# A change to a kernel

A Trainium2 kernel in raw Bass. Each change is traced through the code before it is run; then its result is given, and at the end why.

## The inputs

From the reference program:

~~~python
kernel_name = 'mk_macaron_d1_jaxref_r8_3cca5e'
_drawn_inputs = setup_inputs
def setup_inputs(seed: int=0):
    np.random.seed(seed)
    _w = jnp.asarray
    def _L0_attn_setup():
        import jax, jax.numpy as jnp
        import numpy as np
        N_HEAD = 16
        D_K = 64
        D_V = 64
        EMBED = 128
        BATCH = 4
        SEQ = 256
        key = jax.random.key(seed)
        ks = jax.random.split(key, 12)
        s = lambda d: 1.0 / np.sqrt(d)
        u = lambda k, shape, d: jax.random.uniform(k, shape, jnp.float32, -s(d), s(d))
        return {'z': jax.random.normal(ks[0], (BATCH, SEQ, EMBED), jnp.float32), 'wq': u(ks[1], (EMBED, D_K), D_K), 'wk': u(ks[2], (EMBED, D_K), D_K), 'wv': u(ks[3], (EMBED, D_V), D_V), 'fcq_w': u(ks[4], (D_K, N_HEAD * D_K), D_K), 'fcq_b': u(ks[5], (N_HEAD * D_K,), N_HEAD * D_K), 'fck_w': u(ks[6], (D_K, N_HEAD * D_K), D_K), 'fck_b': u(ks[7], (N_HEAD * D_K,), N_HEAD * D_K), 'fcv_w': u(ks[8], (D_V, N_HEAD * D_V), D_V), 'fcv_b': u(ks[9], (N_HEAD * D_V,), N_HEAD * D_V), 'fco_w': u(ks[10], (N_HEAD * D_V, EMBED), EMBED), 'fco_b': u(ks[11], (EMBED,), EMBED)}
    _L0_attn_in = _L0_attn_setup()
    def _L0_ffn_setup():
        import jax, jax.numpy as jnp
        import numpy as np
        DIM = 128
        HIDDEN = 384
        SCALE = 1.0 / 127.0
        def _dequant(w_int, dtype):
            return w_int.astype(dtype) * jnp.asarray(SCALE, dtype)
        key = jax.random.key(seed)
        k_x, k_g, k_u, k_d = jax.random.split(key, 4)
        x = jax.random.normal(k_x, (4, 256, DIM), dtype=jnp.float32)
        w_gate = jax.random.randint(k_g, (HIDDEN, DIM), -127, 128, dtype=jnp.int32)
        w_up = jax.random.randint(k_u, (HIDDEN, DIM), -127, 128, dtype=jnp.int32)
        w_down = jax.random.randint(k_d, (DIM, HIDDEN), -127, 128, dtype=jnp.int32)
        return {'x': x, 'w_gate': w_gate, 'w_up': w_up, 'w_down': w_down}
    _L0_ffn_in = _L0_ffn_setup()
    _d = {'L0_attn_z': _L0_attn_in['z'], 'L0_attn_wq': _L0_attn_in['wq'], 'L0_attn_wk': _L0_attn_in['wk'], 'L0_attn_wv': _L0_attn_in['wv'], 'L0_attn_fcq_w': _L0_attn_in['fcq_w'], 'L0_attn_fcq_b': _L0_attn_in['fcq_b'], 'L0_attn_fck_w': _L0_attn_in['fck_w'], 'L0_attn_fck_b': _L0_attn_in['fck_b'], 'L0_attn_fcv_w': _L0_attn_in['fcv_w'], 'L0_attn_fcv_b': _L0_attn_in['fcv_b'], 'L0_attn_fco_w': _L0_attn_in['fco_w'], 'L0_attn_fco_b': _L0_attn_in['fco_b'], 'L0_ffn_w_gate': _L0_ffn_in['w_gate'], 'L0_ffn_w_up': _L0_ffn_in['w_up'], 'L0_ffn_w_down': _L0_ffn_in['w_down']}
    _x0 = _d['L0_attn_z']
    _d['L0_attn_z'] = jax.random.normal(jax.random.fold_in(jax.random.key(seed), 1), (1, 2048, 128), dtype=_x0.dtype)
    del _x0
    return _d
def setup_inputs(seed=0):
    import zlib
    import numpy as np
    out = dict(_drawn_inputs(seed))
    spreads = {}
    factors = {'L0_attn_wq': 8.0,
     'L0_attn_wk': 8.0,
     'L0_attn_wv': 8.0,
     'L0_attn_fcq_w': 8.0,
     'L0_attn_fcq_b': 8.0,
     'L0_attn_fck_w': 8.0,
     'L0_attn_fck_b': 200.0,
     'L0_attn_fcv_w': 8.0,
     'L0_attn_fcv_b': 64.0,
     'L0_attn_fco_w': 8.0,
     'L0_attn_fco_b': 200.0}
    for name, (base, spread) in spreads.items():
        noise = np.random.default_rng([zlib.crc32(name.encode()), seed]).standard_normal(out[name].shape)
        drawn = base * np.exp(spread * noise) if base else spread * noise
        out[name] = jnp.asarray(drawn.astype(out[name].dtype))
    for name, factor in factors.items():
        out[name] = (out[name] * factor).astype(out[name].dtype)
    return out
~~~

## The kernel

This version passes the check below.

~~~python
from contextlib import ExitStack
import concourse.bass as bass
from concourse import mybir
F32 = mybir.dt.float32
F32R = mybir.dt.float32r
F16 = mybir.dt.float16
I32 = mybir.dt.int32
ALU = mybir.AluOpType
ACT = mybir.ActivationFunctionType
AXX = mybir.AxisListType.X
P = 128
SEQ, EMBED, HIDDEN = 2048, 128, 384
HEADS, DK = 16, 64
EPS = 1e-5
SCALE = 1.0 / 127.0
T_RANGE = 4096.0
TILES = SEQ // P
QB = 512
NQB = SEQ // QB
TPB = QB // P
KPS = 2
SPB = TILES // KPS
HC = HIDDEN // P
G_ALL = HEADS * NQB
STEPS = G_ALL * SPB
AHEAD = 2
LAG = 3
PAIR = 2 * NQB * SPB
FIRST = 6
ROUNDS = HEADS // 2 - 1
RING = 4
FFN_ORDER = [("T", 0), ("T", 1), ("H", 0), ("T", 2), ("H", 1), ("D", 0), ("T", 3), ("H", 2), ("D", 1),
             ("H", 3), ("D", 2), ("D", 3)]
PROJECTIONS = {(0, 2): ("k", 0), (0, 7): ("k", 1), (1, 2): ("k", 2), (1, 4): ("k", 3), (1, 7): ("q", 0),
               (2, 2): ("q", 1), (2, 7): ("q", 2), (3, 2): ("q", 3)}
def side_jobs(t):
    g, j = divmod(t, SPB)
    h, b = divmod(g, NQB)
    jobs = []
    if j == 1 and g + 1 < G_ALL:
        jobs.append(("maxima", g + 1, 0))
    if (b, j) in PROJECTIONS and h + 1 < HEADS:
        what, i = PROJECTIONS[b, j]
        jobs.append((what, h + 1, i))
    if j == LAG and g >= 1:
        jobs.append(("sums", g - 1, 0))
    if j == LAG + 2 and g >= 1:
        jobs.append(("out", g - 1, 0))
    return jobs
def has_scores(t):
    return t < STEPS
def has_product(t):
    return LAG <= t < STEPS + LAG
def has_maxima(t):
    return t < STEPS - AHEAD * SPB
JOBS_PER_PAIR = sum(2 + len(side_jobs(PAIR + t)) for t in range(PAIR))
def jobs_through(t, job):
    before = sum(2 * has_maxima(u) + len(side_jobs(u)) for u in range(t))
    return before + has_maxima(t) + [what for what, _, _ in side_jobs(t)].index(job) + 1
assert JOBS_PER_PAIR % 2 == 0
CHAIN_PER_PAIR = 2 * (NQB + NQB) + 2 * (2 * NQB)
class Turn:
    def __init__(self, local, turn, absolute):
        self.local = local
        self.turn = turn
        self.absolute = absolute
    def value(self, n, per_pair):
        return n if self.turn is None else self.turn * per_pair + n
    def t(self, offset=0):
        return self.value(self.local + offset, PAIR)
def run_steps(engine, step):
    for n in range(FIRST):
        step(Turn(n, None, n))
    with engine.Fori(0, ROUNDS) as turn:
        for n in range(FIRST, FIRST + PAIR):
            step(Turn(n, turn, n + PAIR))
    for n in range(ROUNDS * PAIR + FIRST, STEPS + SPB):
        step(Turn(n, None, n))
class Count:
    def __init__(self, per_pair):
        self.n = 0
        self.per_pair = per_pair
        self.entered = None
    def add(self, at):
        if at.turn is not None and self.entered is None:
            self.entered = self.n
        if at.turn is None and self.entered is not None:
            assert self.n == self.entered + self.per_pair, (self.n, self.entered, self.per_pair)
            self.n = self.entered + ROUNDS * self.per_pair
            self.entered = None
        self.n += 1
    def count(self, at):
        if at.turn is None and self.entered is not None:
            return self.entered + ROUNDS * self.per_pair
        return self.n
    def value(self, at, n=None):
        return at.value(self.n if n is None else n, self.per_pair)
def build(nc, z, wq, wk, wv, fcq_w, fcq_b, fck_w, fck_b, fcv_w, fcv_b, fco_w, fco_b, w_gate, w_up, w_down,
          out):
    ctx = ExitStack()
    with ctx:
        def sb(name, shape, dt=F32):
            return ctx.enter_context(nc.sbuf_tensor(name, shape, dt))
        def sem(name):
            return ctx.enter_context(nc.semaphore(name))
        X = sb("X", [P, TILES, EMBED])
        XN = sb("XN", [P, TILES, EMBED])
        XT = sb("XT", [P, SEQ])
        OUT = XN
        stats = sb("stats", [P, TILES, 6])
        meanvar = sb("meanvar", [P, TILES, 2])
        std = sb("std", [P, TILES])
        rstd = sb("rstd", [P, TILES])
        ident = sb("ident", [P, P])
        ones = sb("ones", [P, P])
        ones16 = sb("ones16", [P, 32], F16)
        quarter = sb("quarter", [P, 2])
        epsc = sb("epsc", [P, 1])
        w_int = sb("w_int", [P, 3, HIDDEN], I32)
        w_deq = sb("w_deq", [P, 3, HIDDEN])
        w_t = sb("w_t", [P, 3, HIDDEN])
        work = sb("work", [P, 2 * HC * QB])
        hT = work[:, :].rearrange("p (r c q) -> p r c q", r=2, c=HC)
        Pf = work[:, 0:2 * KPS * QB].rearrange("p (r n) -> p r n", r=2)
        sg = sb("sg", [P, 2, QB])
        w_in = sb("w_in", [P, 3, 2, DK])
        fqk = sb("fqk", [P, 2 * HEADS * DK])
        fq, fk = (fqk[:, i * HEADS * DK:(i + 1) * HEADS * DK].rearrange("p (h d) -> p h d", h=HEADS)
                  for i in range(2))
        Pl = fqk[:, :].bitcast(F16).rearrange("p (r n) -> p r n", r=RING)
        fv = sb("fv", [DK, HEADS * DK])
        fvT = sb("fvT", [P, HEADS // 2, 2, DK])
        fo_u = sb("fo_u", [P, HEADS // 2 * EMBED])
        fo = fo_u[:, :].rearrange("p (c e) -> p c e", e=EMBED)
        U, sums = fo_u[:, 0:QB], fo_u[:, QB:2 * QB]
        b_rows = sb("b_rows", [HEADS, 4, DK])
        bv_rows = sb("bv_rows", [HEADS // 2, P])
        bo_row = sb("bo_row", [1, EMBED])
        bqk = sb("bqk", [P, HEADS, 2])
        bh = sb("bh", [P, 2])
        bv = sb("bv", [P, HEADS // 2])
        W4 = sb("W4", [P, HEADS, 4, DK], F32R)
        Wh = sb("Wh", [P, 4, 2, DK], F32R)
        TQ = sb("TQ", [P, SEQ], F32R)
        TK = sb("TK", [P, SEQ], F32R)
        TV = sb("TV", [P, SEQ])
        TT = sb("TT", [P, TILES, 2, DK], F16)
        amax = sb("amax", [P, 1])
        asafe = sb("asafe", [P, 1])
        arec = sb("arec", [P, 1])
        ascale = sb("ascale", [P, 1])
        aback = sb("aback", [P, 1])
        GG = sb("GG", [P, HEADS * EMBED])
        bout = sb("bout", [P, EMBED])
        KK = [sb(f"KK{i}", [P, SEQ], F32R) for i in range(2)]
        K1 = [sb(f"K1{i}", [P, SEQ], F32R) for i in range(2)]
        QQ = [sb(f"QQ{i}", [P, SEQ], F32R) for i in range(2)]
        QL = [sb(f"QL{i}", [P, SEQ], F32R) for i in range(2)]
        pm = sb("pm", [P, 2, TPB, TILES // TPB])
        nmax = sb("nmax", [P, TPB])
        nm_parts = sb("nm_parts", [P, 2, TPB])
        nm_rows = sb("nm_rows", [2 * TPB, P])
        Ph = sb("Ph", [P, RING, KPS * QB], F16)
        rsum = sb("rsum", [P, TPB])
        banks = ctx.enter_context(nc.psum_tensor("banks", [P, 8, QB], F32))
        S = [banks[:, 0:2, :], banks[:, 2:4, :]]
        UB, SUMB = banks[:, 6, :], banks[:, 7, :]
        JOB_BANKS = [banks[:, 4, :], banks[:, 5, :]]
        gate_banks = [banks[:, 0, :], banks[:, 1, :]]
        up_banks = [banks[:, 2, :], banks[:, 3, :]]
        gen_banks = [banks[:, i, :] for i in range(4, 8)]
        x_in = [sem(f"x_in{i}") for i in range(NQB)]
        wffn_in, watt_in, wfc_in = sem("wffn_in"), sem("watt_in"), sem("wfc_in")
        const_ready = sem("const_ready")
        dve_chain = sem("dve_chain")
        deq_ready = sem("deq_ready")
        stats_ready, std_ready, xn_ready = sem("stats_ready"), sem("std_ready"), sem("xn_ready")
        gen_full, gen_free = sem("gen_full"), sem("gen_free")
        gate_full, silu_ready = sem("gate_full"), sem("silu_ready")
        up_full, h_ready = sem("up_full"), sem("h_ready")
        tv_ready, bout_ready, x_biased = sem("tv_ready"), sem("bout_ready"), sem("x_biased")
        first_max_full, first_max_free = sem("first_max_full"), sem("first_max_free")
        scores_ready, exp_done, lo_ready, product_done = (
            sem("scores_ready"), sem("exp_done"), sem("lo_ready"), sem("product_done"))
        job_full, job_free = sem("job_full"), sem("job_free")
        u_free = sem("u_free")
        nm_ready, nm_rows_ready, nm_written = sem("nm_ready"), sem("nm_rows_ready"), sem("nm_written")
        dve_loop = sem("dve_loop")
        k_hi_written = sem("k_hi_written")
        weights_ready = sem("weights_ready")
        out_ready, stored = sem("out_ready"), sem("stored")
        W_FILLS = 5
        FFN_FILLS = 2 * NQB
        K_EVACUATED = W_FILLS + FFN_FILLS + NQB + 2 * NQB + NQB
        block = ctx.enter_context(nc.Block())
        def write_k_hi(sp, h, emptied, count):
            sp.wait_ge(emptied, count)
            sp.dma_start(K1[h % 2][0:DK, :].bitcast(F32), KK[h % 2][0:DK, :].bitcast(F32)).then_inc(k_hi_written, 16)
        def write_maxima_rows(sp, g, count):
            sp.wait_ge(nm_rows_ready, count)
            ql = QL[g // NQB % 2]
            b = g % NQB
            sp.dma_start(ql[DK:DK + 2, QB * b:QB * (b + 1)].bitcast(F32), nm_rows[:, :]).then_inc(nm_written, 16)
        def n_of(at, g):
            return g if at.turn is None else g - 2 * NQB
        def head_of(at, h):
            return h if at.turn is None else at.turn * 2 + (h - 2)
        def stage_weights(head):
            own = bass.ds(head, 1)
            for twice in range(2):
                nc.vector.tensor_copy(Wh[:, :, twice, :],
                                      W4[:, own, :, :].bitcast(F32).rearrange("p o a d -> p (o a) d"))
            return nc.vector.tensor_copy(bh[:, :], bqk[:, own, :].rearrange("p o a -> p (o a)"))
        def evacuate_k(h, b, full, link_):
            own = slice(QB * b, QB * (b + 1))
            kk = KK[h % 2]
            link_(nc.vector.tensor_scalar(kk[:, own], full, bh[:, 1:2], None, ALU.add))
            return nc.vector.scalar_tensor_tensor(kk[DK:P, own], full[DK:P, :], bh[DK:P, 1:2],
                                                  kk[DK:P, own].bitcast(F32), ALU.add, ALU.subtract)
        def evacuate_q(h, b, full, link_):
            own = slice(QB * b, QB * (b + 1))
            qq, ql = QQ[h % 2], QL[h % 2]
            link_(nc.vector.tensor_scalar(qq[:, own], full, bh[:, 0:1], None, ALU.add))
            return nc.vector.scalar_tensor_tensor(ql[0:DK, own], full[0:DK, :], bh[0:DK, 0:1],
                                                  qq[0:DK, own].bitcast(F32), ALU.add, ALU.subtract)
        def negate_maxima(g, link_):
            link_(nc.vector.tensor_reduce(nmax[:, :], pm[:, g % 2, :, :], AXX, ALU.max, negate=True))
            link_(nc.vector.tensor_copy(nm_parts[:, 0, :].bitcast(F32R), nmax[:, :]))
            return nc.vector.tensor_tensor(nm_parts[:, 1, :].bitcast(F32R), nmax[:, :], nm_parts[:, 0, :],
                                           ALU.subtract)
        @block.sync
        def _(sp):
            z_view = z.rearrange("o (b t p) d -> b p (o t) d", p=P, t=TPB)
            for b in range(NQB):
                sp.dma_start(X[:, TPB * b:TPB * (b + 1), :], z_view[b]).then_inc(x_in[b], 16)
            for i, w in enumerate((wq, wk, wv)):
                for twice in range(2):
                    sp.dma_start(w_in[:, i, twice, :], w).then_inc(watt_in, 16)
            sp.wait_ge(const_ready, 11)
            write_k_hi(sp, 0, gen_free, K_EVACUATED)
            def rows_of_block(g, turn):
                write_maxima_rows(sp, g, g + 1 if turn is None else turn * (2 * NQB) + (g + 1))
                h, b = divmod(g, NQB)
                if b == 2 and h + 1 < HEADS:
                    kb, kj = next(at for at, (what, i) in PROJECTIONS.items() if (what, i) == ("k", NQB - 1))
                    n = jobs_through((h * NQB + kb) * SPB + kj, "k")
                    write_k_hi(sp, h + 1, job_free, n if turn is None else turn * JOBS_PER_PAIR + n)
            rows_of_block(0, None)
            with sp.Fori(0, ROUNDS) as turn:
                for g in range(1, 1 + 2 * NQB):
                    rows_of_block(g, turn)
            for g in range(1 + ROUNDS * 2 * NQB, G_ALL):
                rows_of_block(g, None)
            out_view = out.rearrange("o (b t p) d -> b p (o t) d", p=P, t=TPB)
            for b in range(NQB):
                sp.wait_ge(out_ready, b + 1)
                sp.dma_start(out_view[b], OUT[:, TPB * b:TPB * (b + 1), :]).then_inc(stored, 16)
            sp.wait_ge(stored, 16 * NQB)
        @block.gpsimd
        def _(pool):
            def fill(ins, n):
                ins.then_inc(const_ready, 1)
                pool.wait_ge(const_ready, n)
            fill(nc.gpsimd.memset(ident[:, :], 0.0), 1)
            fill(nc.gpsimd.affine_select(out=ident[:, :], in_=ident[:, :], compare_op=ALU.not_equal, fill=1.0,
                                         base=0, pattern=[[-1, P]], channel_multiplier=1), 2)
            fill(nc.gpsimd.memset(ones[:, :], 1.0), 3)
            fill(nc.gpsimd.memset(ones16[:, :], 1.0), 4)
            fill(nc.gpsimd.memset(quarter[:, :], 1.0 / 32.0), 5)
            for i in range(2):
                fill(nc.gpsimd.memset(QL[i][DK:P, :].bitcast(F32), 0.0), 6 + 3 * i)
                fill(nc.gpsimd.memset(K1[i][DK:P, :].bitcast(F32), 0.0), 7 + 3 * i)
                fill(nc.gpsimd.memset(K1[i][DK:DK + 2, :].bitcast(F32), 1.0), 8 + 3 * i)
            pool.wait_ge(bout_ready, 1)
            pool.wait_ge(xn_ready, 2 * NQB)
            for t in range(TILES):
                nc.gpsimd.tensor_tensor(X[:, t, :], X[:, t, :], bout[:, :], ALU.add).then_inc(x_biased, 1)
            def step(at):
                t = at.absolute
                if not has_scores(t):
                    return
                pool.wait_ge(exp_done, at.t(1))
                if t >= RING:
                    pool.wait_ge(product_done, at.t(1 - RING))
                nc.gpsimd.tensor_tensor(Pl[:, t % RING, :], Pf[:, t % 2, :], Ph[:, t % RING, :],
                                        ALU.subtract).then_inc(lo_ready, 1)
            run_steps(nc.gpsimd, step)
        @block.scalar
        def _(act):
            for i, w in enumerate((w_gate, w_up)):
                act.dma_start(w_int[:, i, :].rearrange("p (c d) -> p c d", c=HC),
                              w.rearrange("(c p) d -> p c d", p=P)).then_inc(wffn_in, 16)
            act.dma_start(w_int[:, 2, :], w_down).then_inc(wffn_in, 16)
            for rows, w in ((b_rows[:, 0, :], fcq_b), (b_rows[:, 1, :], fcq_b),
                            (b_rows[:, 2, :], fck_b), (b_rows[:, 3, :], fck_b)):
                act.dma_start(rows, w.rearrange("(h d) -> h d", d=DK)).then_inc(wfc_in, 16)
            act.dma_start(bv_rows[:, :], fcv_b.rearrange("(h d) -> h d", d=P)).then_inc(wfc_in, 16)
            act.dma_start(bo_row[:, :], fco_b.rearrange("(o d) -> o d", o=1)).then_inc(wfc_in, 16)
            act.dma_start(fv[:, :], fcv_w).then_inc(wfc_in, 16)
            act.dma_start(fo[:, :, :], fco_w.rearrange("(c p) e -> p c e", p=P)).then_inc(wfc_in, 16)
            for f, w in ((fq, fcq_w), (fk, fck_w)):
                for half in range(2):
                    act.dma_start(f[DK * half:DK * (half + 1), :, :].rearrange("p h d -> p (h d)"),
                                  w).then_inc(wfc_in, 16)
            def layer_norm(n):
                act.wait_ge(stats_ready, n + 1)
                nc.scalar.activation(std[:, :], meanvar[:, :, 1], ACT.Sqrt, bias=epsc[:, :]).then_inc(std_ready, 1)
            def ffn(n):
                for b in range(NQB):
                    for c in range(HC):
                        k = (n * NQB + b) * HC + c
                        act.wait_ge(gate_full, k + 1)
                        if k >= 2:
                            act.wait_ge(h_ready, k - 1)
                        nc.scalar.activation(sg[:, k % 2, :], gate_banks[k % 2], ACT.Silu).then_inc(silu_ready, 1)
            layer_norm(0)
            ffn(0)
            layer_norm(1)
            def step(at):
                t = at.absolute
                if not has_scores(t):
                    return
                act.wait_ge(scores_ready, at.t(1))
                if t >= RING:
                    act.wait_ge(product_done, at.t(1 - RING))
                scores = S[t % 2]
                nc.scalar.activation(Ph[:, t % RING, :].rearrange("p (k q) -> p k q", k=KPS), scores, ACT.Exp)
                if t >= 2:
                    act.wait_ge(lo_ready, at.t(-1))
                nc.scalar.activation(Pf[:, t % 2, :].rearrange("p (k q) -> p k q", k=KPS), scores,
                                     ACT.Exp).then_inc(exp_done, 1)
            def step_and_products(at):
                step(at)
                t = at.absolute
                if t % SPB == LAG - 1 and SPB <= t < STEPS + SPB:
                    act.wait_ge(product_done, at.t(1 - LAG))
                    nc.scalar.copy(U, UB)
                    nc.scalar.copy(sums, SUMB).then_inc(u_free, 1)
            run_steps(nc.scalar, step_and_products)
            layer_norm(2)
            ffn(1)
        @block.vector
        def _(dve):
            chained = [0]
            gen = [0]
            def link(ins):
                chained[0] += 1
                ins.then_inc(dve_chain, 1)
                dve.wait_ge(dve_chain, chained[0])
            def take():
                gen[0] += 1
                dve.wait_ge(gen_full, gen[0])
                return gen_banks[(gen[0] - 1) % 4]
            def layer_norm(n):
                for t in range(TILES):
                    if n == 0 and t % TPB == 0:
                        dve.wait_ge(x_in[t // TPB], 16)
                    last = nc.vector.bn_stats(stats[:, t, :], X[:, t, :])
                link(last)
                for t in range(TILES):
                    last = nc.vector.bn_aggr(meanvar[:, t, :], stats[:, t, :])
                last.then_inc(stats_ready, 1)
                dve.wait_ge(stats_ready, n + 1)
                dve.wait_ge(std_ready, n + 1)
                link(nc.vector.reciprocal(rstd[:, :], std[:, :]))
                for t in range(TILES):
                    ins = nc.vector.tensor_scalar(XN[:, t, :], X[:, t, :], meanvar[:, t, 0:1], rstd[:, t:t + 1],
                                                  ALU.subtract, ALU.mult)
                    if t % TPB == TPB - 1:
                        ins.then_inc(xn_ready, 1)
            def ffn(n):
                for what, b in FFN_ORDER:
                    if what == "T":
                        nc.vector.tensor_copy(XT[:, QB * b:QB * (b + 1)], take()).then_inc(gen_free, 1)
                    elif what == "H":
                        for c in range(HC):
                            k = (n * NQB + b) * HC + c
                            dve.wait_ge(up_full, k + 1)
                            dve.wait_ge(silu_ready, k + 1)
                            nc.vector.tensor_tensor(hT[:, b % 2, c, :], up_banks[k % 2], sg[:, k % 2, :],
                                                    ALU.mult).then_inc(h_ready, 1)
                    else:
                        full = take().rearrange("p (t d) -> p t d", t=TPB)
                        own = slice(TPB * b, TPB * (b + 1))
                        ins = nc.vector.scalar_tensor_tensor((X if n == 0 else OUT)[:, own, :], full, 0.5,
                                                             X[:, own, :], ALU.mult, ALU.add)
                        ins.then_inc(gen_free, 1)
                        if n == 1:
                            dve.wait_ge(gen_free, gen[0])
                            nc.vector.tensor_copy(rsum[:, 0:1], epsc[:, :]).then_inc(out_ready, 1)
            nc.vector.memset(epsc[:, :], EPS).then_inc(dve_chain, 1)
            chained[0] += 1
            dve.wait_ge(wffn_in, 16 * 3)
            for i in range(3):
                nc.vector.tensor_scalar(w_deq[:, i, :], w_int[:, i, :], SCALE, None, ALU.mult).then_inc(deq_ready, 1)
            layer_norm(0)
            for i in range(3):
                nc.vector.tensor_copy(w_t[:, i, :], take()[:, 0:HIDDEN]).then_inc(gen_free, 1)
            full = take()
            nc.vector.tensor_scalar(bqk[:, :, 0], full[:, 0:HEADS], DK ** -0.5, None, ALU.mult)
            nc.vector.tensor_copy(bqk[:, :, 1], full[:, HEADS:2 * HEADS])
            nc.vector.tensor_copy(bv[:, :], full[:, 2 * HEADS:2 * HEADS + HEADS // 2]).then_inc(gen_free, 1)
            full = take().rearrange("p (c d) -> p c d", c=HEADS // 2)
            nc.vector.tensor_copy(fvT[:, :, 0, :], full)
            nc.vector.tensor_copy(fvT[:, :, 1, :], full).then_inc(gen_free, 1)
            ffn(0)
            dve.wait_ge(gen_free, gen[0])
            layer_norm(1)
            for i, (f, scale) in enumerate(((fq, DK ** -0.5), (fk, 1.0))):
                link(nc.vector.tensor_scalar(W4[:, :, 2 * i, :], f[:, :, :], scale, None, ALU.mult))
                link(nc.vector.scalar_tensor_tensor(W4[:, :, 2 * i + 1, :], f[:, :, :], scale,
                                                    W4[:, :, 2 * i, :].bitcast(F32), ALU.mult, ALU.subtract))
            for b in range(NQB):
                nc.vector.tensor_copy(XT[:, QB * b:QB * (b + 1)], take()).then_inc(gen_free, 1)
            link(stage_weights(0))
            for T in (TK, TQ):
                for b in range(NQB):
                    full, own = take(), slice(QB * b, QB * (b + 1))
                    link(nc.vector.tensor_copy(T[:, own], full))
                    nc.vector.tensor_tensor(T[DK:P, own], full[DK:P, :], T[DK:P, own].bitcast(F32),
                                            ALU.subtract).then_inc(gen_free, 1)
            for b in range(NQB):
                evacuate_k(0, b, take(), link).then_inc(gen_free, 1)
            for b in range(NQB):
                evacuate_q(0, b, take(), link).then_inc(gen_free, 1)
            for i in range(AHEAD * TPB * 2):
                tile, half = divmod(i, 2)
                g, tile = divmod(tile, TPB)
                dve.wait_ge(first_max_full, i + 1)
                nc.vector.reduce_max(pm[:, g, tile, 2 * half:2 * half + 2], S[i % 2], AXX).then_inc(first_max_free, 1)
            dve.wait_ge(first_max_free, AHEAD * TPB * 2)
            negate_maxima(0, link).then_inc(nm_ready, 1)
            nc.vector.tensor_copy(nm_rows[:, :], take()[0:2 * TPB, 0:P]).then_inc(nm_rows_ready, 1)
            dve.wait_ge(nm_rows_ready, 1)
            nc.vector.tensor_copy(rsum[:, 0:1], epsc[:, :]).then_inc(gen_free, 1)
            for b in range(NQB):
                ins = nc.vector.tensor_copy(TV[:, QB * b:QB * (b + 1)], take())
                ins.then_inc(gen_free, 1)
            dve.wait_ge(gen_free, gen[0])
            link(nc.vector.tensor_reduce(amax[:, :], TV[:, :], AXX, ALU.max, apply_absolute_value=True))
            link(nc.vector.tensor_scalar(asafe[:, :], amax[:, :], 1e-30, None, ALU.max))
            link(nc.vector.reciprocal(arec[:, :], asafe[:, :]))
            link(nc.vector.tensor_scalar(ascale[:, :], arec[:, :], T_RANGE, None, ALU.mult))
            link(nc.vector.tensor_scalar(aback[:, :], asafe[:, :], 1.0 / T_RANGE, None, ALU.mult))
            nc.vector.tensor_scalar(TV[:, :], TV[:, :], ascale[:, :], None, ALU.mult).then_inc(tv_ready, 1)
            half_tiles = TILES // 2
            for i in range(2):
                full = take().rearrange("p (t d) -> p t d", t=half_tiles)
                own = slice(half_tiles * i, half_tiles * (i + 1))
                link(nc.vector.tensor_copy(TT[:, own, 0, :], full))
                nc.vector.tensor_tensor(TT[:, own, 1, :], full, TT[:, own, 0, :], ALU.subtract).then_inc(gen_free, 1)
            for i in range(4):
                own = GG[:, :].rearrange("p (a k r e) -> p a k r e", a=2, k=4, r=2)[:, i // 2, :, i % 2, :]
                nc.vector.tensor_scalar(own, take().rearrange("p (k e) -> p k e", k=4), aback[:, :], None,
                                        ALU.mult).then_inc(gen_free, 1)
            nc.vector.tensor_copy(bout[:, :], take()[:, 0:EMBED]).then_inc(gen_free, 1)
            dve.wait_ge(gen_free, gen[0])
            nc.vector.tensor_copy(rsum[:, 0:1], epsc[:, :]).then_inc(bout_ready, 1)
            jobs = Count(JOBS_PER_PAIR)
            chain = Count(CHAIN_PER_PAIR)
            sums_job = [0]
            def step(at):
                t = at.absolute
                g, j = divmod(t, SPB)
                b = g % NQB
                def loop_link(ins):
                    chain.add(at)
                    ins.then_inc(dve_loop, 1)
                    dve.wait_ge(dve_loop, chain.value(at))
                def take_job():
                    jobs.add(at)
                    dve.wait_ge(job_full, jobs.value(at))
                    return JOB_BANKS[(jobs.n - 1) % 2]
                def reduce_maxima(i):
                    chunk = 2 * (j % 2) + i
                    nc.vector.reduce_max(pm[:, g % 2, j // 2, chunk:chunk + 1], take_job(), AXX
                                         ).then_inc(job_free, 1)
                if j == 0 and g + 1 < G_ALL:
                    if g >= 1:
                        dve.wait_ge(job_free, jobs.value(at))
                    negate_maxima(g + 1, loop_link).then_inc(nm_ready, 1)
                if has_maxima(t):
                    reduce_maxima(0)
                for job, n, i in side_jobs(t):
                    SIDE = take_job()
                    if job == "maxima":
                        dve.wait_ge(nm_written, at.value(16 * n_of(at, n), 16 * 2 * NQB))
                        nc.vector.tensor_copy(nm_rows[:, :], SIDE[0:2 * TPB, 0:P]).then_inc(nm_rows_ready, 1)
                        dve.wait_ge(nm_rows_ready, at.value(n_of(at, n) + 1, 2 * NQB))
                        nc.vector.tensor_copy(amax[:, :], epsc[:, :]).then_inc(job_free, 1)
                    elif job == "k":
                        evacuate_k(n, i, SIDE, loop_link).then_inc(job_free, 1)
                    elif job == "q":
                        evacuate_q(n, i, SIDE, loop_link).then_inc(job_free, 1)
                    elif job == "sums":
                        if not has_maxima(t):
                            dve.wait_ge(job_free, jobs.n - 1)
                        nc.vector.reciprocal(rsum[:, :], SIDE[:, 0:2 * TPB].rearrange("p (t o) -> p t o", o=2)[:, :, 0]
                                             ).then_inc(job_free, 1)
                        sums_job[0] = jobs.n
                    else:
                        dve.wait_ge(job_free, jobs.value(at, sums_job[0]))
                        if g == 1:
                            dve.wait_ge(x_biased, TILES)
                        for q in range(TPB):
                            tile = TPB * (n % NQB) + q
                            ins = nc.vector.scalar_tensor_tensor(X[:, tile, :], SIDE[:, P * q:P * (q + 1)],
                                                                 rsum[:, q:q + 1], X[:, tile, :], ALU.mult, ALU.add)
                        ins.then_inc(job_free, 1)
                if has_maxima(t):
                    reduce_maxima(1)
                if b == 3 and j == SPB - 1 and g // NQB + 2 < HEADS:
                    stage_weights(head_of(at, g // NQB + 2)).then_inc(weights_ready, 1)
            stage_weights(1).then_inc(weights_ready, 1)
            run_steps(nc.vector, step)
            dve.wait_ge(job_free, jobs.n)
            layer_norm(2)
            ffn(1)
        @block.tensor
        def _(pe):
            gen = [0]
            def give():
                gen[0] += 1
                if gen[0] > 4:
                    pe.wait_ge(gen_free, gen[0] - 4)
                return gen_banks[(gen[0] - 1) % 4]
            def transpose(to, of):
                k, m = of.shape
                return nc.tensor.transpose(to, of, ident[0:k, 0:k])
            def block_transposes(n, b):
                full = give()
                pe.wait_ge(xn_ready, n * NQB + b + 1)
                for i in range(TPB):
                    last = transpose(full[:, P * i:P * (i + 1)], XN[:, TPB * b + i, :])
                last.then_inc(gen_full, 1)
            def ffn(n, emptied):
                blocks_emptied = {}
                done = emptied
                for what, b in FFN_ORDER:
                    if what == "T":
                        block_transposes(2 * n if n else 0, b)
                        done += 1
                        blocks_emptied[b] = done
                    elif what == "H":
                        pe.wait_ge(gen_free, blocks_emptied[b])
                        for c in range(HC):
                            k = (n * NQB + b) * HC + c
                            if k >= 2:
                                pe.wait_ge(h_ready, k - 1)
                            for full, w, done_sem in ((gate_banks, 0, gate_full), (up_banks, 1, up_full)):
                                nc.tensor.matmul(full[k % 2], w_t[:, w, P * c:P * (c + 1)],
                                                 XT[:, QB * b:QB * (b + 1)], start=True, stop=True
                                                 ).then_inc(done_sem, 1)
                    else:
                        full = give()
                        done += 1
                        pe.wait_ge(h_ready, (n * NQB + b + 1) * HC)
                        for i in range(TPB):
                            for c in range(HC):
                                last = nc.tensor.matmul(full[:, P * i:P * (i + 1)],
                                                        hT[:, b % 2, c, P * i:P * (i + 1)],
                                                        w_t[:, 2, P * c:P * (c + 1)], start=c == 0, stop=c == HC - 1)
                        last.then_inc(gen_full, 1)
            def project(full, parts, T, b):
                for i in range(2):
                    last = nc.tensor.matmul(full, Wh[:, parts + i, :, :].rearrange("p a d -> p (a d)"),
                                            T[:, QB * b:QB * (b + 1)], start=i == 0, stop=i == 1)
                return last
            pe.wait_ge(const_ready, 2)
            for i in range(3):
                full = give()
                pe.wait_ge(deq_ready, i + 1)
                for c in range(HC):
                    last = transpose(full[:, P * c:P * (c + 1)], w_deq[:, i, P * c:P * (c + 1)])
                last.then_inc(gen_full, 1)
            full = give()
            pe.wait_ge(wfc_in, 16 * 12)
            transpose(full[:, 0:HEADS], b_rows[:, 0:2, :].rearrange("p a d -> p (a d)"))
            transpose(full[:, HEADS:2 * HEADS], b_rows[:, 2:4, :].rearrange("p a d -> p (a d)"))
            transpose(full[:, 2 * HEADS:2 * HEADS + HEADS // 2], bv_rows[:, :]).then_inc(gen_full, 1)
            full = give()
            for c in range(HEADS // 2):
                last = transpose(full[:, DK * c:DK * (c + 1)], fv[:, P * c:P * (c + 1)])
            last.then_inc(gen_full, 1)
            pe.wait_ge(gen_free, 3)
            ffn(0, W_FILLS)
            for b in range(NQB):
                block_transposes(1, b)
            base = gen[0]
            pe.wait_ge(watt_in, 16 * 6)
            def input_projection(i):
                for b in range(NQB):
                    full = give()
                    pe.wait_ge(gen_free, base - NQB + b + 1)
                    nc.tensor.matmul(full, w_in[:, i, :, :].rearrange("p a d -> p (a d)"),
                                     XT[:, QB * b:QB * (b + 1)], start=True, stop=True).then_inc(gen_full, 1)
            input_projection(1)
            input_projection(0)
            for parts, T, before in ((2, TK, base + NQB), (0, TQ, base + 2 * NQB)):
                for b in range(NQB):
                    full = give()
                    pe.wait_ge(gen_free, before - NQB + NQB - (NQB - 1 - b))
                    project(full, parts, T, b).then_inc(gen_full, 1)
            pe.wait_ge(gen_free, gen[0])
            for i in range(AHEAD * TPB * 2):
                tile, half = divmod(i, 2)
                if i >= 2:
                    pe.wait_ge(first_max_free, i - 1)
                for c in range(2):
                    keys = QB * (2 * half + c)
                    last = nc.tensor.matmul(S[i % 2][:, c, :], QQ[0][:, P * tile:P * (tile + 1)],
                                            KK[0][:, keys:keys + QB], start=True, stop=True)
                last.then_inc(first_max_full, 1)
            full = give()
            pe.wait_ge(nm_ready, 1)
            transpose(full[0:2 * TPB, 0:P], nm_parts[:, :, :].rearrange("p a t -> p (a t)")).then_inc(gen_full, 1)
            input_projection(2)
            pe.wait_ge(tv_ready, 1)
            for i in range(2):
                full = give()
                for t in range(TILES // 2):
                    tile = TILES // 2 * i + t
                    last = transpose(full[:, DK * t:DK * (t + 1)], TV[0:DK, P * tile:P * (tile + 1)])
                last.then_inc(gen_full, 1)
            for i in range(4):
                full = give()
                for k in range(4):
                    h = 8 * (i // 2) + 2 * k + i % 2
                    rows = slice(DK * (h % 2), DK * (h % 2 + 1))
                    last = nc.tensor.matmul(full[:, P * k:P * (k + 1)],
                                            fvT[rows, h // 2, :, :].rearrange("p a d -> p (a d)"),
                                            fo[rows, h // 2, :], start=True, stop=True)
                last.then_inc(gen_full, 1)
            full = give()
            pe.wait_ge(const_ready, 11)
            for c in range(HEADS // 2):
                nc.tensor.matmul(full[:, 0:EMBED], bv[:, c:c + 1].to_broadcast([P, P]), fo[:, c, :],
                                 start=c == 0, stop=False)
            nc.tensor.matmul(full[:, 0:EMBED], ones[0:1, :], bo_row[:, :], start=False, stop=True
                             ).then_inc(gen_full, 1)
            pe.wait_ge(gen_free, gen[0])
            pe.wait_ge(first_max_free, AHEAD * TPB * 2)
            jobs = Count(JOBS_PER_PAIR)
            def give_job(at):
                if jobs.n >= 2:
                    pe.wait_ge(job_free, at.value(jobs.count(at) - 1, JOBS_PER_PAIR))
                jobs.add(at)
                return JOB_BANKS[(jobs.n - 1) % 2]
            def maxima(at, i):
                t = at.absolute
                g, j = divmod(t, SPB)
                gm = g + AHEAD
                hm, bm = divmod(gm, NQB)
                tile = TPB * bm + j // 2
                keys = QB * (2 * (j % 2) + i)
                nc.tensor.matmul(give_job(at), QQ[hm % 2][:, P * tile:P * (tile + 1)], KK[hm % 2][:, keys:keys + QB],
                                 start=True, stop=True).then_inc(job_full, 1)
            def products_hi(at):
                s = at.absolute - LAG
                js = s % SPB
                pe.wait_ge(lo_ready, at.t(1 - LAG))
                if js == 0 and s >= SPB:
                    pe.wait_ge(u_free, at.value(n_of(at, s // SPB), 2 * NQB))
                for k in range(KPS):
                    tile = KPS * js + k
                    nc.tensor.matmul(UB, TT[:, tile, :, :].rearrange("p a d -> p (a d)"),
                                     Ph[:, s % RING, QB * k:QB * (k + 1)], start=js == 0 and k == 0, stop=False,
                                     skip_group_check=True)
            def products_lo(at):
                s = at.absolute - LAG
                js = s % SPB
                for k in range(KPS):
                    tile = KPS * js + k
                    nc.tensor.matmul(UB[DK * k:DK * (k + 1), :], TT[:, tile, 0, :],
                                     Pl[:, s % RING, QB * k:QB * (k + 1)], start=False, stop=js == SPB - 1,
                                     skip_group_check=True)
                for i in range(4):
                    part = (Ph, Pl)[i // 2]
                    last = nc.tensor.matmul(SUMB[32 * i:32 * (i + 1), :], ones16[:, :],
                                            part[:, s % RING, QB * (i % 2):QB * (i % 2 + 1)],
                                            start=js == 0, stop=js == SPB - 1)
                last.then_inc(product_done, 1)
            def step(at):
                t = at.absolute
                g, j = divmod(t, SPB)
                b, h = g % NQB, g // NQB
                if has_scores(t):
                    if j == 0 and b == 0:
                        pe.wait_ge(k_hi_written, at.value(16 * (h + 1 - (0 if at.turn is None else 2)), 16 * 2))
                    if j == 0:
                        pe.wait_ge(nm_written, at.value(16 * (n_of(at, g) + 1), 16 * 2 * NQB))
                    if t >= 2:
                        pe.wait_ge(exp_done, at.t(-1))
                    cols = slice(QB * b, QB * (b + 1))
                    for k in range(KPS):
                        tile = KPS * j + k
                        keys = slice(P * tile, P * (tile + 1))
                        nc.tensor.matmul(S[t % 2][:, k, :], KK[h % 2][:, keys], QQ[h % 2][:, cols],
                                         start=True, stop=False)
                        last = nc.tensor.matmul(S[t % 2][:, k, :], K1[h % 2][:, keys], QL[h % 2][:, cols],
                                                start=False, stop=True)
                    last.then_inc(scores_ready, 1)
                if has_maxima(t):
                    maxima(at, 0)
                if has_product(t):
                    products_hi(at)
                for job, n, i in side_jobs(t):
                    SIDE = give_job(at)
                    if job == "maxima":
                        pe.wait_ge(nm_ready, at.value(n_of(at, n) + 1, 2 * NQB))
                        last = transpose(SIDE[0:2 * TPB, 0:P], nm_parts[:, :, :].rearrange("p a t -> p (a t)"))
                    elif job in "kq":
                        if job == "k" and i == 0:
                            pe.wait_ge(weights_ready, at.value(n - (0 if at.turn is None else 2), 2))
                        last = project(SIDE, 2 if job == "k" else 0, TK if job == "k" else TQ, i)
                    elif job == "sums":
                        pe.wait_ge(u_free, at.value(n_of(at, n) + 1, 2 * NQB))
                        for q in range(TPB):
                            last = nc.tensor.matmul(SIDE[:, 2 * q:2 * q + 2], sums[:, P * q:P * (q + 1)],
                                                    quarter[:, :], start=True, stop=True)
                    else:
                        head = head_of(at, n // NQB)
                        for q in range(TPB):
                            last = nc.tensor.matmul(SIDE[:, P * q:P * (q + 1)], U[:, P * q:P * (q + 1)],
                                                    GG[:, bass.ds(head * EMBED, EMBED)], start=True, stop=True)
                    last.then_inc(job_full, 1)
                if has_product(t):
                    products_lo(at)
                if has_maxima(t):
                    maxima(at, 1)
            run_steps(nc.tensor, step)
            pe.wait_ge(job_free, jobs.n)
            ffn(1, gen[0])
_INPUTS = ("z", "wq", "wk", "wv", "fcq_w", "fcq_b", "fck_w", "fck_b", "fcv_w", "fcv_b", "fco_w", "fco_b")
_FFN = ("w_gate", "w_up", "w_down")
def kernel(**inputs):
    import numpy as np
    import concourse.bacc as bacc
    from concourse.bass_utils import run_bass_kernel_spmd
    nc = bacc.Bacc("TRN2", target_bir_lowering=False, num_devices=1)
    arrays, args = {}, {}
    for name in _INPUTS + _FFN:
        a = np.ascontiguousarray(inputs[("L0_attn_" if name in _INPUTS else "L0_ffn_") + name])
        arrays[f"in_{name}"] = a
        args[name] = nc.dram_tensor(f"in_{name}", a.shape, mybir.dt.from_np(a.dtype), kind="ExternalInput").ap()
    args["out"] = nc.dram_tensor("out", (1, SEQ, EMBED), F32, kind="ExternalOutput").ap()
    build(nc, **args)
    result = run_bass_kernel_spmd(nc, [arrays], core_ids=[0])
    return result.results[0]["out"]
~~~

## The check

Each version is built for the chip and then run in the instruction-level simulator with its race detector on. The run must end, and the outputs must be finite and agree with the reference within bounds. A version can fail by a data race, a semaphore race, a deadlock, NaN or inf, wrong values, a read of memory that it has not written, or a refusal by the build. The simulator fills memory that was never written with NaN and refuses most reads of bytes that still belong to an earlier tile.

## Change 1, to the kernel above

~~~diff
--- before.py
+++ after.py
@@ -114,7 +114,6 @@
         ident = sb("ident", [P, P])
         ones = sb("ones", [P, P])
         ones16 = sb("ones16", [P, 32], F16)
-        quarter = sb("quarter", [P, 2])
         epsc = sb("epsc", [P, 1])
         w_int = sb("w_int", [P, 3, HIDDEN], I32)
         w_deq = sb("w_deq", [P, 3, HIDDEN])
@@ -161,7 +160,9 @@
         nm_parts = sb("nm_parts", [P, 2, TPB])
         nm_rows = sb("nm_rows", [2 * TPB, P])
         Ph = sb("Ph", [P, RING, KPS * QB], F16)
-        rsum = sb("rsum", [P, TPB])
+        signal = sb("signal", [P, 1])
+        parts_sum = sb("parts_sum", [P, 1])
+        rsum = sb("rsum", [P, 2, TPB])
         banks = ctx.enter_context(nc.psum_tensor("banks", [P, 8, QB], F32))
         S = [banks[:, 0:2, :], banks[:, 2:4, :]]
         UB, SUMB = banks[:, 6, :], banks[:, 7, :]
@@ -266,7 +267,7 @@
                                          base=0, pattern=[[-1, P]], channel_multiplier=1), 2)
             fill(nc.gpsimd.memset(ones[:, :], 1.0), 3)
             fill(nc.gpsimd.memset(ones16[:, :], 1.0), 4)
-            fill(nc.gpsimd.memset(quarter[:, :], 1.0 / 32.0), 5)
+            fill(nc.gpsimd.memset(parts_sum[:, :], 1.0 / 32), 5)
             for i in range(2):
                 fill(nc.gpsimd.memset(QL[i][DK:P, :].bitcast(F32), 0.0), 6 + 3 * i)
                 fill(nc.gpsimd.memset(K1[i][DK:P, :].bitcast(F32), 0.0), 7 + 3 * i)
@@ -387,7 +388,7 @@
                         ins.then_inc(gen_free, 1)
                         if n == 1:
                             dve.wait_ge(gen_free, gen[0])
-                            nc.vector.tensor_copy(rsum[:, 0:1], epsc[:, :]).then_inc(out_ready, 1)
+                            nc.vector.tensor_copy(signal[:, :], epsc[:, :]).then_inc(out_ready, 1)
             nc.vector.memset(epsc[:, :], EPS).then_inc(dve_chain, 1)
             chained[0] += 1
             dve.wait_ge(wffn_in, 16 * 3)
@@ -432,7 +433,7 @@
             negate_maxima(0, link).then_inc(nm_ready, 1)
             nc.vector.tensor_copy(nm_rows[:, :], take()[0:2 * TPB, 0:P]).then_inc(nm_rows_ready, 1)
             dve.wait_ge(nm_rows_ready, 1)
-            nc.vector.tensor_copy(rsum[:, 0:1], epsc[:, :]).then_inc(gen_free, 1)
+            nc.vector.tensor_copy(signal[:, :], epsc[:, :]).then_inc(gen_free, 1)
             for b in range(NQB):
                 ins = nc.vector.tensor_copy(TV[:, QB * b:QB * (b + 1)], take())
                 ins.then_inc(gen_free, 1)
@@ -455,7 +456,7 @@
                                         ALU.mult).then_inc(gen_free, 1)
             nc.vector.tensor_copy(bout[:, :], take()[:, 0:EMBED]).then_inc(gen_free, 1)
             dve.wait_ge(gen_free, gen[0])
-            nc.vector.tensor_copy(rsum[:, 0:1], epsc[:, :]).then_inc(bout_ready, 1)
+            nc.vector.tensor_copy(signal[:, :], epsc[:, :]).then_inc(bout_ready, 1)
             jobs = Count(JOBS_PER_PAIR)
             chain = Count(CHAIN_PER_PAIR)
             sums_job = [0]
@@ -487,16 +488,13 @@
                         dve.wait_ge(nm_written, at.value(16 * n_of(at, n), 16 * 2 * NQB))
                         nc.vector.tensor_copy(nm_rows[:, :], SIDE[0:2 * TPB, 0:P]).then_inc(nm_rows_ready, 1)
                         dve.wait_ge(nm_rows_ready, at.value(n_of(at, n) + 1, 2 * NQB))
-                        nc.vector.tensor_copy(amax[:, :], epsc[:, :]).then_inc(job_free, 1)
+                        nc.vector.tensor_copy(signal[:, :], epsc[:, :]).then_inc(job_free, 1)
                     elif job == "k":
                         evacuate_k(n, i, SIDE, loop_link).then_inc(job_free, 1)
                     elif job == "q":
                         evacuate_q(n, i, SIDE, loop_link).then_inc(job_free, 1)
                     elif job == "sums":
-                        if not has_maxima(t):
-                            dve.wait_ge(job_free, jobs.n - 1)
-                        nc.vector.reciprocal(rsum[:, :], SIDE[:, 0:2 * TPB].rearrange("p (t o) -> p t o", o=2)[:, :, 0]
-                                             ).then_inc(job_free, 1)
+                        nc.vector.reciprocal(rsum[:, n % 2, :], SIDE[:, 0:TPB]).then_inc(job_free, 1)
                         sums_job[0] = jobs.n
                     else:
                         dve.wait_ge(job_free, jobs.value(at, sums_job[0]))
@@ -505,7 +503,7 @@
                         for q in range(TPB):
                             tile = TPB * (n % NQB) + q
                             ins = nc.vector.scalar_tensor_tensor(X[:, tile, :], SIDE[:, P * q:P * (q + 1)],
-                                                                 rsum[:, q:q + 1], X[:, tile, :], ALU.mult, ALU.add)
+                                                                 rsum[:, n % 2, q:q + 1], X[:, tile, :], ALU.mult, ALU.add)
                         ins.then_inc(job_free, 1)
                 if has_maxima(t):
                     reduce_maxima(1)
@@ -716,8 +714,8 @@
                     elif job == "sums":
                         pe.wait_ge(u_free, at.value(n_of(at, n) + 1, 2 * NQB))
                         for q in range(TPB):
-                            last = nc.tensor.matmul(SIDE[:, 2 * q:2 * q + 2], sums[:, P * q:P * (q + 1)],
-                                                    quarter[:, :], start=True, stop=True)
+                            last = nc.tensor.matmul(SIDE[:, q:q + 1], sums[:, P * q:P * (q + 1)], parts_sum[:, :],
+                                                    start=True, stop=True)
                     else:
                         head = head_of(at, n // NQB)
                         for q in range(TPB):
~~~

### Trace

1. Diff, hunk by hunk.
 - `quarter` [P,2] goes.
 - `signal` [P,1] and `parts_sum` [P,1] come; `rsum` grows from [P,TPB] to [P,2,TPB].
 - Pool's fifth constant fill now writes `parts_sum` with 1/32.
 - Three completion-marker copies (out_ready, gen_free, bout_ready) write `signal` instead of `rsum[:, 0:1]`.
 - The "maxima" marker writes `signal` instead of `amax` and still increments job_free.
 - "sums" on DVE drops the wait `if not has_maxima(t): dve.wait_ge(job_free, jobs.n - 1)`; it writes `rsum[:, n % 2, :]` from `SIDE[:, 0:TPB]`.
 - "out" reads `rsum[:, n % 2, q:q + 1]`.
 - "sums" on PE writes one column per q with `parts_sum` moving.

2. Space. Is there room? In bytes per partition: X, XN, XT 24576; stats to rstd 640; ident, ones, ones16, quarter, epsc 1100; w_int, w_deq, w_t 13824; work 12288; sg 4096; w_in 1536; fqk 8192; fv, fvT, fo_u 12288; bias rows 2048; bqk, bh, bv 168; W4 16384; Wh 2048; TQ, TK, TV 24576; TT 4096; five a-scalars 20; GG 8192; bout 512; KK, K1, QQ, QL 65536; pm, nmax, nm_parts, nm_rows 688; Ph 8192; rsum 16. The sum is 211016. The change adds 4 + 4 + 16 - 8 = 16, so 211032. The Trainium skill's SBUF page gives about 208 KiB usable, 212992. Rounding every small tensor up to 32 bytes adds under 300. It fits with about 1.5 KB left.

3. `parts_sum`: who writes it before PE reads it? Pool's `fill(..., 5)` increments const_ready, waits for 5, and then continues to 11. PE executes `pe.wait_ge(const_ready, 11)` before the bout matmuls, ahead of `run_steps`. The write therefore precedes every "sums" matmul. No other use of `quarter` remains in the printed code.

4. Operands of the new matmul. Stationary is `sums[:, P*q:P*(q+1)]`, [128,128] F32; moving is `parts_sum` [128,1] F32; output is `SIDE[:, q:q+1]`, [128,1] fp32 in one bank. K matches at 128. Could a one-column moving operand be refused? Both operands are plain F32, not F32R; the TensorE page's cycle table lists free dim 1–64, and no printed rule asks for an even count. The page does not discuss an fp32 one-column case further.

5. Value. SUMB holds four parts, each repeated over 32 partitions by ones16. Summing 128 partitions times 1/32 yields the total of the four parts. Previously two equal columns were computed and the even ones read; now column q is the same number. `start=True` for q=1 clears has_written bits of the bank, not data, by the PSUM page, so column 0 survives. DVE reads columns 0..3, all written. Shape [128,4] matches `rsum[:, n % 2, :]`.

6. Bank ordering. DVE's `take_job()` waits for job_full, incremented by the last of four matmuls; the TensorE page states matmuls complete in program order. PE's next use of that bank waits for job_free in `give_job`. Counts are untouched: one job per "sums" still.

7. `rsum` read after write. "out" still waits `jobs.value(at, sums_job[0])`, the count right after the reciprocal for the same g. Both jobs sit at j=3 and j=5 of one g, so sums_job is fresh. In the Fori body locals 6..69 map to absolute 70..133, so n is 8..15; every turn shifts real n by 8, hence n % 2 stays the same as the real parity. In the prologue g=0 has neither job.

8. The removed wait: can reciprocal n overwrite a slot that an earlier "out" still reads? Readers of slot n % 2 are "out" n-2. Middle trip: n=10 writes slot 0; "out" 8 read it. Between them "out" 9 waited for job_free to reach the count of "sums" 9, and "out" 8 incremented job_free before "sums" 9 did, on the strict-FIFO VectorE. Thus "out" 8 had finished.
 Tail, where the wait used to act (t ≥ 496): t=499 writes slot 1 (n=61), reader "out" 59 is behind the wait of "out" 60 at t=493. t=507 writes slot 0 (n=62), reader "out" 60 at t=493 is behind the wait at t=501. t=515 writes slot 1 (n=63), reader "out" 61 at t=501 is behind the wait of "out" 62 at t=509. First trip: n=0 and n=1 have no earlier reader. The two slots make the old wait unnecessary.

9. Did the removed wait also order X? "out" reads and writes tiles 4*(n%4)..+3; the same tiles return four blocks later, with three intervening "out" waits. In the end `dve.wait_ge(job_free, jobs.n)` precedes layer_norm(2). Neither relied on the dropped line.

10. `signal` writes one after another: are they ordered, if same-engine write-after-write needs it? After the gen_free marker, `dve.wait_ge(gen_free, gen[0])` follows before the bout_ready copy. From the bout_ready copy to the first "maxima" at t=1, `negate_maxima(1, loop_link)` at t=0 waits on dve_loop for a later DVE instruction, and the nm_rows_ready wait stands directly in front. Later "maxima" copies each follow their own nm_rows_ready wait. In ffn(1), `dve.wait_ge(gen_free, gen[0])` precedes each copy. Nobody reads `signal`.

11. Does the marker still signal the right thing? It issues after the wait on nm_rows_ready, so job_free is raised only once the copy out of SIDE has finished. Source `epsc` was memset at the start, and `link` waits cover it. `amax` is no longer touched in the loop, and its last reader was in setup. Uninitialised `rsum` bytes are never read before the reciprocal.

12. Weighing. No fault was found. The riskiest new access is the reciprocal's write to `rsum[:, n % 2, :]` without the tail wait; `dve.wait_ge(job_free, jobs.value(at, sums_job[0]))` of the preceding "out" closes it. A smaller doubt is the one-column fp32 matmul. The forecast is a pass.

Verdict before the run: it passes the check (chance of passing: 91 in 100).

### Result

The version passed the check.

## Why change 1 passed

A near version failed with a data race:

~~~text
RaceCondition: Single-core race (core 0)
WRITE(rsum) without proper synchronization with prior op READ(rsum) which is DVE instruction #2113, but this WRITE is only synchronized with DVE instructions through #2112.
Prior Instruction I-3283 : DVE TensorScalarPtr wait:S[job_free]>=1298 out=[dt.float32@X_set+512:[[2048, 128], [1, 128]]] in=[dt.float32@banks_set+2048:[[4096, 128], [1, 128]], dt.float32@rsum_set:[[4, 128], [1, 1]], dt.float32@X_set+512:[[2048, 128], [1, 128]]] op0=AluOpType.mult reverse0=False op1=AluOpType.add reverse1=False apply_transpose=False is_tensor_scalar_addr=False is_scalar_tensor_tensor=True is_tensor_tensor_scan=False negate_second_output=False 
[cut]
~~~

From that version to this one (the hunks that bear on the fault; 4 others are left out):

~~~diff
--- before.py
+++ after.py
@@ -161,6 +161,7 @@
         nm_rows = sb("nm_rows", [2 * TPB, P])
         Ph = sb("Ph", [P, RING, KPS * QB], F16)
+        signal = sb("signal", [P, 1])
         parts_sum = sb("parts_sum", [P, 1])
-        rsum = sb("rsum", [P, TPB])
+        rsum = sb("rsum", [P, 2, TPB])
         banks = ctx.enter_context(nc.psum_tensor("banks", [P, 8, QB], F32))
         S = [banks[:, 0:2, :], banks[:, 2:4, :]]
@@ -494,5 +495,5 @@
                         evacuate_q(n, i, SIDE, loop_link).then_inc(job_free, 1)
                     elif job == "sums":
-                        nc.vector.reciprocal(rsum[:, :], SIDE[:, 0:TPB]).then_inc(job_free, 1)
+                        nc.vector.reciprocal(rsum[:, n % 2, :], SIDE[:, 0:TPB]).then_inc(job_free, 1)
                         sums_job[0] = jobs.n
                     else:
@@ -503,5 +504,5 @@
                             tile = TPB * (n % NQB) + q
                             ins = nc.vector.scalar_tensor_tensor(X[:, tile, :], SIDE[:, P * q:P * (q + 1)],
-                                                                 rsum[:, q:q + 1], X[:, tile, :], ALU.mult, ALU.add)
+                                                                 rsum[:, n % 2, q:q + 1], X[:, tile, :], ALU.mult, ALU.add)
                         ins.then_inc(job_free, 1)
                 if has_maxima(t):
~~~

The place most likely to break is the tail, where the reciprocal of "sums" overwrites `rsum` without the dropped `dve.wait_ge(job_free, jobs.n - 1)`.

The near version kept one `rsum` slot. Its message names a read of `rsum_set` at column 0 with `wait:S[job_free]>=1298`, writing X at offset 512, which is tile 4. Counting jobs, "sums" 61 is number 1298, so the reader is "out" 61 (t=501), job 1299. The unsynchronized writer is likely the reciprocal of "sums" 62 at t=507, job 1300. It is ordered only through #2112, likely the reciprocal that "out" 61 waited for. PE's `give_job` for job 1300 waits for 1298, so it does not cover job 1299.

Earlier, the `job_free` wait at j == 0 before `negate_maxima` ordered the previous "out"; that branch last runs at g=62. In the original kernel the dropped wait asked for 1299 here.

Now `rsum[:, n % 2, :]` gives "sums" 62 the slot last read by "out" 60, whose increment lies within the 1298 already awaited by "out" 61. The deciding rule comes from the message: a same-engine overwrite needs a wait or an explicit drain covering the earlier read.

The trace in hindsight. The forecast was right. Step 8 decided it: the reader of slot n % 2 is "out" n-2, and the wait of "out" n-1 covers it at t=499, 507 and 515. The recount agrees, as do the byte sum 211016 and the loop's n of 8 to 15. The pass settles, for the build and simulator, the one-column fp32 matmul doubt of step 4; the chip was not run.

To carry over. When a wait that guards a reused buffer is dropped in favour of two slots, check in the tail, where other waits have ended, that some remaining wait covers the reader two uses back before each overwrite.
